# A change to a kernel

A Trainium2 kernel in raw Bass. Each change is traced through the code before it is run; then its result is given, and at the end why.

## The inputs

From the reference program:

~~~python
kernel_name = 'mk_xattn_seq_d1_seqx_r2_027cd3'
~~~

The reference program's inputs, by name, type and shape:

~~~text
x: float32 [8, 224, 512]
ctx_1024: float32 [8, 750, 512]
mask_BxS_bf0: bool [8, 224]
L0_xattn_sa_wqkv: float32 [512, 1536]
L0_xattn_sa_wproj: float32 [512, 512]
L0_xattn_sa_bproj: float32 [512]
L0_xattn_ed_wkv: float32 [512, 1024]
L0_xattn_ed_wq: float32 [512, 512]
L0_xattn_ed_wproj: float32 [512, 512]
L0_xattn_ed_bproj: float32 [512]
L0_xattn_ff_w1: float32 [512, 2048]
L0_xattn_ff_b1: float32 [2048]
L0_xattn_ff_w2: float32 [2048, 512]
L0_xattn_ff_b2: float32 [512]
L0_xattn_ln1_g: float32 [512]
L0_xattn_ln1_b: float32 [512]
L0_xattn_ln2_g: float32 [512]
L0_xattn_ln2_b: float32 [512]
L0_xattn_ln3_g: float32 [512]
L0_xattn_ln3_b: float32 [512]
~~~

## The kernel

This version passes the check below. Parts that the changes do not touch are left out, as marked.

~~~python
from contextlib import ExitStack
import concourse.bass as bass
from concourse import mybir
ALU = mybir.AluOpType
ACT = mybir.ActivationFunctionType
AX_X = mybir.AxisListType.X
F32 = mybir.dt.float32
F32R = mybir.dt.float32r
U8 = mybir.dt.uint8
P = 128
LN_EPS = 1e-5
CTX_TILES = 6
MASKED = -1e30
HI, LO = 0, 1
PASSES = ((HI, HI), (HI, LO), (LO, HI))
class WeightSplitter:
    def __init__(self, units, stage, landed, hi_done, lo_done):
        self.units, self.stage, self.landed = units, stage, landed
        self.hi_done, self.lo_done = hi_done, lo_done
    def load(self, sp, first=0, last=None):
        depth = len(self.stage)
        for n, (src, _, _) in list(enumerate(self.units))[first:last]:
            if n >= depth:
                sp.wait_ge(self.lo_done, n - depth + 1)
            sp.dma_start(self.stage[n % depth], src).then_inc(self.landed[n % depth], 16)
    def round_hi(self, act, n):
        depth = len(self.stage)
        _, dst, view = self.units[n]
        act.wait_ge(self.landed[n % depth], 16 * (n // depth + 1))
        act.copy(dst[:, HI], view(self.stage[n % depth])).then_inc(self.hi_done, 1)
    def keep_lo(self, eng, n):
        _, dst, view = self.units[n]
        eng.wait_ge(self.hi_done, n + 1)
        eng.tensor_tensor(dst[:, LO], view(self.stage[n % len(self.stage)]), dst[:, HI].bitcast(F32),
                          ALU.subtract).then_inc(self.lo_done, 1)
def stored(tile):
    return tile
def by_heads(tile):
    return tile.rearrange("p k (g j d) -> p (k g) j d", j=4, d=32)
def weight_halves(src, dst, interleave=None):
    src = src.rearrange("(k p) n -> p k n", p=P)
    if interleave is None:
        return [(src[:, 2 * h:2 * h + 2], dst[:, :, 2 * h:2 * h + 2], stored) for h in range(2)]
    return [(src[:, 2 * h:2 * h + 2],
             dst[:, :, 2 * h:2 * h + 2].rearrange("p s k (g d j) -> p s (k g) j d", g=4, d=interleave), by_heads)
            for h in range(2)]
class LayerNorm:
    def __init__(self, name, sem, sb, part, tiles, neg_half, offset):
        self.part, self.tiles, self.neg_half = part, tiles, neg_half
        self.rstd = sb(f"{name}_rstd", [part, tiles], F32, offset)
        self.var_eps = sb(f"{name}_var_eps", [part, tiles], F32, offset + 32)
        self.mean_var = sb(f"{name}_mean_var", [part, tiles, 2], F32, offset + 64)
        self.stats = sb(f"{name}_stats", [part, tiles + 1, 6], F32, offset + 64 + 32 * -(-tiles // 4))
        self.stats_done = sem(f"{name}_stats_done")
        self.aggr_done = sem(f"{name}_aggr_done")
        self.eps_done = sem(f"{name}_eps_done")
        self.rstd_done = sem(f"{name}_rstd_done")
        self.xhat_done = sem(f"{name}_xhat_done")
    def statistics(self, dve, t, src):
        dve.bn_stats(self.stats[:, t, :], src).then_inc(self.stats_done, 1)
    def variance(self, dve, r):
        n = self.tiles
        dve.wait_ge(self.stats_done, r * n + n)
        dve.memset(self.stats[:, n, :], 0.0)
        for t in range(n):
            dve.bn_aggr(self.mean_var[:, t, :], self.stats[:, t, :]).then_inc(self.aggr_done, 1)
        dve.wait_ge(self.aggr_done, r * n + n)
        dve.tensor_scalar(self.var_eps[:], self.mean_var[:, :, 1], LN_EPS, None, ALU.add).then_inc(self.eps_done, 1)
    def inverse_root(self, pool, r):
        pool.wait_ge(self.eps_done, r + 1)
        pool.tensor_tensor(self.rstd[:], self.var_eps[:], self.neg_half[0:self.part, 0:self.tiles],
                           ALU.pow).then_inc(self.rstd_done, 1)
    def normalise(self, eng, r, t, src, dst):
        if t == 0:
            eng.wait_ge(self.rstd_done, r + 1)
        eng.tensor_scalar(dst, src, self.mean_var[:, t, 0:1], self.rstd[:, t:t + 1],
                          ALU.subtract, ALU.mult).then_inc(self.xhat_done, 1)
class Banks:
    def __init__(self, plan, psum, read):
        self.psum, self.read = psum, read
        self.place, used, taken = {}, [0, 0], [-1, -1]
        keys = [self.key(item) for item in plan]
        ends = {key: n for n, key in enumerate(keys)}
        for key in keys:
            if key is not None and key not in self.place:
                bank = taken.index(min(taken))
                self.place[key] = bank, used[bank]
                used[bank] += 1
                taken[bank] = ends[key]
    @staticmethod
    def key(item):
        stage, name = item[:2]
        if stage == "sa":
            return item if name in ("Q", "K", "V", "P", "R", "Y") else None
        if name == "T":
            return item[:5]
        return item[:4] if name in ("K", "V", "E") else None
    def bank(self, key):
        return self.place[key][0]
    def wait_free(self, pe, key):
        bank, n = self.place[key]
        if n > 0:
            pe.wait_ge(self.read[bank], n)
    def wait_psum(self, eng, key):
        bank, n = self.place[key]
        eng.wait_ge(self.psum[bank], n + 1)
    def wait_read(self, eng, key):
        bank, n = self.place[key]
        eng.wait_ge(self.read[bank], n + 1)
def split_exactly(pool, one, hi, lo, src, hi_done, count):
    pool.tensor_tensor(hi, src, one[:].to_broadcast(list(src.shape)), ALU.mult).then_inc(hi_done, 1)
    pool.wait_ge(hi_done, count)
    return pool.tensor_tensor(lo, src, hi.bitcast(F32), ALU.subtract)
def product(pe, acc, lhs, rhs):
    steps = [(k, a, b) for k in range(4) for a, b in PASSES]
    for n, (k, a, b) in enumerate(steps):
        mm = pe.matmul(acc, lhs(a, k), rhs(b, k), start=n == 0, stop=n == len(steps) - 1)
    return mm
FIRST_ROUNDED = {0: (3,), 2: (4,), 3: (5,), 5: (6,), 7: (7, 8, 9), 9: (10,), 11: (11, 12, 13), 13: (14,), 15: (15,)}
NEXT_ROUNDED = {5: (0,), 7: (1,), 8: (2,), 9: (3,), 11: (4,), 13: (5,), 15: (6, 7)}
def feed_forward(nc, top, cn, at, ps, weights, ctx_tokens, x, ff_w1, ff_b1, ff_w2, ff_b2, ed_bproj, ln_params, next_weights,
                 x_cols, cols, ffn_out):
    B, T, C = x.shape
    FF = ff_w1.shape[1]
    KT, HT, CH = C // P, FF // P, FF // C
    TOK = 2 * P
    HALVES = B * T // TOK
    RING = HT // 2
    groups = [(0,)] + [(h, h + 1) for h in range(1, HALVES, 2)]
    LAST = len(groups) - 1
    tiles = [[2 * h + t for h in halves for t in range(2)] for halves in groups]
    TILES = 2 * HALVES
# ... lines 133 to 135 left out
    def sem(name):
        return top.enter_context(nc.semaphore("ff_" + name))
    def sb(name, shape, dt, offset):
        return at("ff_" + name, shape, dt, offset)
# ... lines 140 to 159 left out
    relu_done, hhi_done, hlo_done, y_done = (sem(n) for n in ("relu_done", "hhi_done", "hlo_done", "y_done"))
    y_stored = [sem(f"y_stored{i}") for i in range(2)]
    bias_ready, vec_landed, vec_psum, columns_ready = (
        sem(n) for n in ("bias_ready", "vec_landed", "vec_psum", "columns_ready"))
# ... lines 164 to 169 left out
    FFN = len(units)
# ... lines 171 to 174 left out
    def place(h):
        return slice(TOK * ((h + 1) % 2), TOK * ((h + 1) % 2) + TOK)
    def tokens(g):
        return place(0) if g == 0 else slice(0, 2 * TOK)
    def width(g):
        return TOK * len(groups[g])
    def rounded_behind(g, m):
        if g == LAST:
            return [FFN + u for u in NEXT_ROUNDED.get(m, ())]
        return FIRST_ROUNDED.get(m, ()) if g == 0 else ()
    def load_x(sp, h):
        if h > 0:
            sp.wait_ge(ln.xhat_done, 2 * h)
        sp.dma_start(xin[:], x_rows[h]).then_inc(x_landed, 16)
    def store_columns(sp, h):
        sp.wait_ge(cols_written, h + 1)
        sp.dma_start(col_halves[h], xcol).then_inc(cols_stored, 16)
    def store_result(sp, n):
        sp.wait_ge(y_done, n + 1)
        sp.dma_start(ffn_rows[n], y[:, n % 2]).then_inc(y_stored[n % 2], 16)
    def sync(sp):
        load_x(sp, 0)
# ... lines 197 to 218 left out
        sp.wait_ge(cols_stored, 16 * HALVES)
        sp.wait_ge(ws.lo_done, len(units) - 2)
        sp.dma_start(cols["tile"], x_cols[0]).then_inc(cols["landed"], 16)
    def last_store(sp):
        for n in tiles[LAST]:
            store_result(sp, n)
    def gpsimd(pool):
# ... lines 226 to 233 left out
        ln.inverse_root(pool, 0)
        pool.wait_ge(ws.lo_done, 1)
        ws.keep_lo(pool, 1)
        for g in range(len(groups)):
# ... lines 238 to 248 left out
        def prepare(h):
            for k in range(KT):
                act.wait_ge(xT_psum, KT * h + (k | 1) + 1)
                if k == 0 and h > 0:
                    act.wait_ge(cols_written, h + 1)
                act.activation(xT_f32[:, k, place(h)], ps_x[:, k], ACT.Identity, bias=cn["columns"][:, 5 * KT + k:5 * KT + k + 1],
                               scale=cn["columns"][:, 4 * KT + k:4 * KT + k + 1]).then_inc(xf_ready, 1)
# ... lines 256 to 275 left out
    def add_bias(dve, n, t):
        dve.wait_ge(y_psum, n + 1)
        if n >= 2:
            dve.wait_ge(y_stored[n % 2], 16 * (n // 2))
        dve.tensor_tensor(y[:, n % 2], ps_y[t], bias[:], ALU.add).then_inc(y_done, 1)
    def vector(dve):
        def normalise(h):
            dve.wait_ge(x_landed, 16 * h + 16)
            for t in range(2):
                ln.statistics(dve, t, xin[:, t])
            ln.variance(dve, h)
            if h > 0:
                dve.wait_ge(cols_stored, 16 * h)
            for t in range(2):
                ln.normalise(dve, h, t, xin[:, t], xhat[:, t])
        def copy_columns(h):
            dve.wait_ge(xT_psum, KT * h + KT)
            if h == 0:
                dve.wait_ge(xf_ready, KT)
            dve.tensor_copy(xcol, ps_x).then_inc(cols_written, 1)
        def split(h, tiles_of):
            for k in tiles_of:
                dve.wait_ge(xf_ready, KT * h + k + 1)
                dve.tensor_copy(xT[:, HI, k, place(h)], xT_f32[:, k, place(h)]).then_inc(xhi_done, 1)
                dve.wait_ge(xhi_done, KT * h + k + 1)
                dve.tensor_tensor(xT[:, LO, k, place(h)], xT_f32[:, k, place(h)], xT[:, HI, k, place(h)].bitcast(F32),
                                  ALU.subtract).then_inc(xlo_done, 1)
        normalise(0)
        ws.keep_lo(dve, 0)
        split(0, range(KT))
        dve.wait_ge(ws.lo_done, 2)
        ws.keep_lo(dve, 2)
        copy_columns(0)
# ... lines 309 to 331 left out
    def last_add(dve):
        for t, n in enumerate(tiles[LAST]):
            add_bias(dve, n, t)
    def result(pe, g, c, of):
        pe.wait_ge(hlo_done, HT * g + KT * c + KT)
        if g == 0:
            pe.wait_ge(ws.lo_done, split_units[2, c])
        if c == 0:
            pe.wait_ge(y_done, tiles[g][0])
# ... lines 341 to 347 left out
    def tensor(pe):
        def transposes(h):
            if h > 0:
                pe.wait_ge(xf_ready, KT * h)
                pe.wait_ge(cols_written, h)
            for k in range(KT):
                for t in range(2):
                    if k == 0:
                        pe.wait_ge(ln.xhat_done, 2 * h + t + 1)
                    mm = pe.transpose(ps_x[:, k, P * t:P * (t + 1)], xhat[:, t, P * k:P * (k + 1)], cn["ident"][:])
                mm.then_inc(xT_psum, 1)
        def hidden(g, c):
            if c == 0 and g > 0:
                pe.wait_ge(xlo_done, KT * (groups[g][-1] + 1))
            if g == 0:
                pe.wait_ge(ws.lo_done, split_units[1, c])
            for m in range(KT * c, KT * c + KT):
                i = HT * g + m
# ... lines 366 to 397 left out
    def last_result(pe):
        result(pe, LAST, CH - 1, range(len(tiles[LAST])))
        pe.wait_ge(y_done, TILES - 2)
    return Stage(sync, gpsimd, scalar, vector, tensor, last={"tensor": last_result, "vector": last_add, "sync": last_store}, done={
        "weights": (ws.lo_done, len(units)), "hidden": (hlo_done, HT * len(groups)), "results": (y_done, TILES),
        "stored_0": (y_stored[0], 8 * TILES), "stored_1": (y_stored[1], 8 * TILES)})
def xattn_kernel(nc, x, ctx_in, mask, wqkv, wproj, bproj, ed_wkv, ed_wq, ed_wproj, ed_bproj,
                 ff_w1, ff_b1, ff_w2, ff_b2, ln1_g, ln1_b, ln2_g, ln2_b, ln3_g, ln3_b, out):
    B, T, C = x.shape
    FF = ff_w1.shape[1]
    KT = C // P
    ffn_out = nc.dram_tensor("ffn_out", (B * T, C), F32, kind="Internal").ap()
    res_out = nc.dram_tensor("res_out", (B, T, C), F32, kind="Internal").ap()
    q2_out = nc.dram_tensor("q2_out", (B, 2, KT, P, T), F32, kind="Internal").ap()
    col_rows = nc.dram_tensor("x_cols", (KT, P, B * T), F32, kind="Internal").ap()
    x_cols = col_rows.rearrange("k p (b t) -> b p k t", t=T)
    with ExitStack() as top:
        cn = {
            "ident": top.enter_context(nc.sbuf_tensor("ident", [P, P], F32)),
            "columns": top.enter_context(nc.sbuf_tensor("columns", [P, 6 * KT + FF // P], F32)),
            "one": top.enter_context(nc.sbuf_tensor("one", [P, 1], F32)),
            "neg_half": top.enter_context(nc.sbuf_tensor("neg_half", [P, 8], F32)),
            "ident_ready": top.enter_context(nc.semaphore("ident_ready")),
        }
        w_a = top.enter_context(nc.sbuf_tensor("w_a", [P, 2, KT, C], F32R))
        w_b_place = nc.sbuf_base
        w_b = top.enter_context(nc.sbuf_tensor("w_b", [P, 2, KT, C], F32R))
        w_staged = nc.alloc_sbuf_tensor_at("w_staged", [P, 2, KT, C], F32, offset=w_b_place)
        ctx_tokens = top.enter_context(nc.sbuf_tensor("ctx_tokens", [P, CTX_TILES, C], F32))
        ctx_landed = top.enter_context(nc.semaphore("ctx_landed"))
        cols = {"tile": ctx_tokens[:, 0:2].rearrange("p a c -> p (a c)")[:, 0:KT * T].rearrange("p (k t) -> p k t", k=KT),
                "dram": col_rows, "landed": top.enter_context(nc.semaphore("cols_landed"))}
        base = nc.sbuf_base
        def at(name, shape, dt, offset):
            return nc.alloc_sbuf_tensor_at(name, shape, dt, offset=base + offset)
        w_c = at("w_c", [P, 2, KT, C], F32R, 22528)
        w_d = at("w_d", [P, 2, KT, C], F32R, 88064)
        ctx_ln = LayerNorm("ctx_ln", lambda n: top.enter_context(nc.semaphore(n)), at,
# ... lines 436 to 439 left out
        pair = top.enter_context(nc.psum_tensor("ps_pair", [P, 2, 512], F32))
        ps = [pair[:, 0], pair[:, 1], *(top.enter_context(nc.psum_tensor(f"ps_{i}", [P, 512], F32))[:] for i in range(2, 8))]
# ... lines 442 to 444 left out
        banks = Banks(plan, *([top.enter_context(nc.semaphore(f"acc_{n}{i}")) for i in range(2)] for n in ("psum", "read")))
        sa = self_attention(nc, top, cn, at, ps, banks, [i[1:] for i in plan if i[0] == "sa"], sa_weights, w_staged, ctx_tokens, ctx_landed,
                            ctx_ln, ctx_in, x, x_cols, cols, mask, bproj, ed_wq, ed_wkv, ff, ffn_out, res_out, q2_out)
# ... lines 448 to 451 left out
            def _(sp):
                ff.sync(sp)
                for stage, *item in plan:
                    if stage != "ff":
                        (sa if stage == "sa" else ca).sync(sp, tuple(item))
                    else:
                        ff.last["sync"](sp)
                sp.wait_ge(*ca.done["stored"])
            @block.gpsimd
            def _(pool):
                ff.gpsimd(pool)
                for stage, *item in plan:
                    if stage != "ff":
                        (sa if stage == "sa" else ca).gpsimd(pool, tuple(item))
            @block.scalar
            def _(act):
                ff.scalar(act)
                for stage, *item in plan:
                    if stage != "ff":
                        (sa if stage == "sa" else ca).scalar(act, tuple(item))
            @block.vector
            def _(dve):
                ff.vector(dve)
                for stage, *item in plan:
                    if stage != "ff":
                        (sa if stage == "sa" else ca).vector(dve, tuple(item))
                    else:
                        ff.last["vector"](dve)
            @block.tensor
            def _(pe):
                ff.tensor(pe)
                for stage, *item in plan:
                    if stage != "ff":
                        (sa if stage == "sa" else ca).tensor(pe, tuple(item))
                    else:
                        ff.last["tensor"](pe)
NEXT_CONTEXT = [-26, -31, -29]
NEXT_MEASURED = {-26: (2,), -25: (3,), -24: (4,), -23: (5,), -21: (0,), -20: (1,)}
LAST_MEASURED = 1
NEXT_NORMALISED = {-18: (0,), -17: (1,), -16: (2,), -15: (3,), -14: (4,), -13: (5,)}
STAGED_NEXT = -17
NEXT_ROUNDED_AT = [-11, -10, -9, -8]
BEFORE, BEHIND = 0, 1
def turned(m, a):
    return ("T", 0, m, a)
def turned_rest(m, a):
    return ("T_rest", 0, m, a)
def keys_of(G, a):
    return [("K", G, a, part) for part in range(2)]
def values_of(t):
    return [("V", 0, t, part) for part in range(2)]
def scores_of(first, last):
    return [("score", 0, u) for u in range(first, last)]
FIRST_IN_TURN = ("score", 0, 0)
EARLY = {
    (-12, BEHIND): [("pad",), turned(0, 0)],
    (-11, BEFORE): [turned_rest(0, 0)],
    (-11, BEHIND): [turned(1, 0)],
    (-10, BEFORE): [turned_rest(1, 0)],
    (-10, BEHIND): [turned(2, 0)],
    (-9, BEFORE): [turned_rest(2, 0)],
    (-9, BEHIND): [turned(3, 0)],
    (-8, BEFORE): [turned_rest(3, 0), ("context", 1, 0)],
    (-8, BEHIND): [turned(0, 1)],
    (-7, BEFORE): [turned_rest(0, 1)],
    (-7, BEHIND): [turned(1, 1)],
    (-6, BEFORE): [turned_rest(1, 1)],
    (-6, BEHIND): [turned(2, 1)],
    (-5, BEFORE): [turned_rest(2, 1)],
    (-5, BEHIND): [turned(3, 1)],
    (-4, BEFORE): [turned_rest(3, 1), ("context", 1, 1)],
    (-4, BEHIND): keys_of(0, 0),
    (-3, BEHIND): [("K_rest", 0, 0)],
    (1, BEHIND): keys_of(0, 1),
    (2, BEHIND): [("K_rest", 0, 1)],
    (6, BEFORE): [("queries", 0), *values_of(0)],
    (7, BEFORE): values_of(1),
    (11, BEHIND): keys_of(1, 0),
    (12, BEHIND): [("K_rest", 1, 0), ("statistics", 1, 0), ("statistics", 1, 1)],
    (13, BEHIND): [*keys_of(1, 1), ("statistics", 1, 2), ("statistics", 1, 3)],
    (15, BEHIND): [("K_rest", 1, 1), ("statistics", 1, 4), ("statistics", 1, 5), ("queries", 1), ("ones",), ("weights",)],
}
def plan_attention(B):
    other = plan_cross_attention(B)
    start = other.index(FIRST_IN_TURN)
    early = [item for slot in EARLY.values() for item in slot]
    assert set(early) >= set(other[:start])
    items = []
    for item in plan_self_attention(B):
        if item[0] == "other_stage":
            items += [("ca",) + o for o in EARLY.get(item[1:], ())]
        else:
            items.append(("sa",) + item)
    behind = items.index(("sa", "T_split", 0, 1)) + 1
    items[behind:behind] = [("ff", "last")]
    return items + [("ca",) + o for o in other[start:]]
class Stage:
    def __init__(self, sync, gpsimd, scalar, vector, tensor, last=None, done=None):
        self.sync, self.gpsimd, self.scalar, self.vector, self.tensor = sync, gpsimd, scalar, vector, tensor
        self.last = last
        self.done = done
    def wait(self, eng, *names):
        for name in names:
            what, n = self.done[name]
            if name in ("outputs", "queries", "values"):
                what.wait_psum(eng, n)
            else:
                eng.wait_ge(what, n)
LAG = 2
ROUNDED = "TRQKY"
FILLS = {0: [("Y", -2, 1)], 1: [("Y", -2, 2)], 2: [("V", 0, 0)], 3: [("V", 0, 1)], 4: [("Y", -2, 3)], 5: [("P", -1, 0)],
         6: [("Q", 1, 0)], 7: [("P", -1, 1)], 8: [("K", 1, 0)], 9: [("Q", 1, 1)], 10: [("K", 1, 1)], 11: [("Q", 1, 2)],
         12: [("K", 1, 2), ("R", -1, 0)], 13: [("Q", 1, 3), ("R", -1, 1)], 14: [("K", 1, 3)], 15: [("Y", -1, 0)]}
LAST_FILLS = {0: [("Y", -2, 3)], 4: [("P", -1, 0)], 5: [("P", -1, 1)],
              10: [("R", -1, 0), ("R", -1, 1)], 12: [("Y", -1, 0)], 13: [("Y", -1, 1)], 14: [("Y", -1, 2), ("Y", -1, 3)]}
LAST_BATCH_FILLS = {0: [("Y", -2, 1)], 1: [("Y", -2, 2)], 2: [("V", 0, 0)], 3: [("V", 0, 1)], 4: [("Y", -2, 3)], 5: [("P", -1, 0)],
                    6: [("P", -1, 1)], 11: [("R", -1, 0)], 12: [("R", -1, 1)], 13: [("Y", -1, 0)], 14: [("Y", -1, 1)], 15: [("Y", -1, 2)]}
Y_WEIGHTS = [3, 5]
FIRST_FILLS = {0: [("Q", 0, 2)], 1: [("K", 0, 2)], 2: [("Q", 0, 3)], 3: [("K", 0, 3)]}
def plan_self_attention(B):
    def after(name, b, m):
        read = [] if name == "P" else [(name + "_read", b, m)]
        rest = {"P": [("P_add", b, m)], "V": [], "R": [("R_split", b, m)]}.get(name, [("split", name, b, m)])
        if (name, m) == ("P", 1):
            rest += [("variance", b), ("finish", b)]
        if (name, m) == ("Y", 3):
            rest.append(("store_queries", b))
        return read, rest
# ... lines 580 to 590 left out
    for n in range(slots):
# ... lines 592 to 602 left out
        G = (n - LAG - 4) // 4
# ... lines 604 to 643 left out
        left = n - 16 * B
        if left in NEXT_ROUNDED_AT:
            u = NEXT_ROUNDED_AT.index(left)
            items.append(("round_next", u))
            rests[n + 1].append(("keep_next", u))
# ... lines 649 to 652 left out
        if b >= B - 1:
            items.append(("other_stage", n - 16 * B, BEHIND))
    return items
def self_attention(nc, top, cn, at, ps, banks, plan, w, w_staged, ctx_tokens, ctx_landed, ctx_ln, ctx_in, x, x_cols, cols, mask, bproj,
                   ed_wq, ed_wkv, ff, ffn_out, res_out, q2_out):
    B, T, C = x.shape
    KT = C // P
    H, HD, GH = 16, 32, 4
    TQ = T // 2
    SCALE = float(C) ** -0.5
    STACK = {"Q": (HI, LO, HI), "K": (HI, HI, LO)}
    KS = 3 * HD
    STACKED = 16 * 3
    TILES = 3
    def sem(name):
        return top.enter_context(nc.semaphore("sa_" + name))
    def sb(name, shape, dt, offset):
        return at("sa_" + name, shape, dt, offset)
# ... lines 671 to 708 left out
    tile_read = [sem(f"tile_read{i}") for i in range(TILES)]
    fin_done, res_stored, y_stored = sem("fin_done"), sem("res_stored"), sem("y_stored")
    wy_units = weight_halves(ed_wq, wy)
    ws = WeightSplitter(wy_units, [ctx_tokens[:, 2:4], ctx_tokens[:, 4:6]], [sem(f"w_landed{i}") for i in range(2)], sem("w_hi"), sem("w_lo"))
    ws_next = WeightSplitter(weight_halves(ed_wkv[:, 0:C], w["q"], HD) + weight_halves(ed_wkv[:, C:2 * C], w["k"]),
                             [w_staged[:, half, 2 * h:2 * h + 2] for half in (HI, LO) for h in range(2)],
                             [sem(f"wn_landed{i}") for i in range(4)], sem("wn_hi"), sem("wn_lo"))
# ... lines 716 to 725 left out
    def bank(item):
        return banks.bank(("sa",) + item)
    def wait_psum(eng, item):
        banks.wait_psum(eng, ("sa",) + item)
    def wait_read(eng, item):
        banks.wait_read(eng, ("sa",) + item)
    def wait_tile_read(eng, item):
        i, n = tile[item]
        eng.wait_ge(tile_read[i], n + 1)
    def wait_tile_free(eng, item):
        i, n = tile[item]
        if n > 0:
            eng.wait_ge(tile_read[i], n)
    def f_tile(item):
        t = f32[:, tile[item][0]]
        return t[:, 0:2 * T].rearrange("p (k t) -> p k t", k=2) if item[0] in "TR" else t[:, 0:T]
    def rounded(item, half):
        name, b, m = item
        if name in ("T", "R"):
            return (xT if name == "T" else rT)[:, half, 2 * m:2 * m + 2, :]
        return yT[:, half, m, :] if name == "Y" else rows[:, "QK".index(name), half, m % 2, :]
    ffn_tokens = ffn_out.rearrange("(b t) c -> b t c", b=B)
    def tokens(a, b):
        return a[b].rearrange("(t p) c -> p t c", p=TQ)
    def load_mask(sp, b):
        sp.dma_start(mask_u8[:], mask[b].partition_broadcast(TQ)).then_inc(mask_landed, 16)
    def load_residual(sp, b):
        sp.dma_start(res[:], tokens(x, b)).then_inc(res_landed, 16)
    def load_ffn(sp, b):
        sp.dma_start(fin[:], tokens(ffn_tokens, b)).then_inc(fin_landed, 16)
    def sync(sp, item):
        name = item[0]
        if name == "start":
            ff.wait(sp, "hidden")
            load_mask(sp, 0)
            ff.wait(sp, "weights")
            ws.load(sp)
        if name == "stage_next":
            wait_psum(sp, ("K", B - 1, KT - 1))
            ws_next.load(sp)
        if name == "load_columns":
            b = item[1]
# ... lines 768 to 780 left out
        if name == "load_residual":
            if item[1] == 0:
                ff.wait(sp, "stored_0", "stored_1")
                sp.dma_start(bias[:], bproj.partition_broadcast(TQ)).then_inc(bias_landed, 16)
            else:
# ... lines 786 to 788 left out
        if name == "store":
            b = item[1]
            sp.wait_ge(fin_done, b + 1)
            sp.dma_start(tokens(res_out, b), fin[:]).then_inc(res_stored, 16)
        if name == "load_ffn":
            if item[1] > 0:
                sp.wait_ge(res_stored, 16 * item[1])
            load_ffn(sp, item[1])
        if name == "store_queries":
            b = item[1]
            wait_tile_read(sp, ("Y", b, KT - 1))
            for half in (HI, LO):
                sp.dma_start(q2_out[b, half].rearrange("k p t -> p k t"), yT[:, half].bitcast(F32))\
                    .then_inc(y_stored, 16)
        if name == "next_context":
            part = item[1]
            if part == 0:
                sp.wait_ge(t_read, 2 * B)
            else:
                sp.wait_ge(ws.lo_done, 2)
            sp.dma_start(ctx[:, 2 * part:2 * part + 2],
                         ctx_in[0].rearrange("(p t) c -> p t c", t=CTX_TILES)[:, 2 * part:2 * part + 2])\
                .then_inc(first_landed[part], 16)
    def gpsimd(pool, item):
        name = item[0]
        if name == "start":
            ff.wait(pool, "hidden")
            pool.memset(causal[:], 0.0).then_inc(causal_ready, 1)
            pool.wait_ge(causal_ready, 1)
# ... lines 818 to 820 left out
        if name == "split":
            _, n, b, m = item
            wait_read(pool, item[1:])
            G = KT * b + m
            if n in "QK" and G >= 2:
                pool.wait_ge(stacked[n][(G - 2) % KT], STACKED * ((G - 2) // KT + 1))
            if n == "Y" and m == 0 and b > 0:
                pool.wait_ge(y_stored, 32 * b)
            split_exactly(pool, cn["one"], rounded(item[1:], HI), rounded(item[1:], LO), f_tile(item[1:]),
                          hi_done, hi_count[item[1:]]).then_inc(tile_read[tile[item[1:]][0]], 1)
# ... lines 831 to 846 left out
        if name == "keep_next":
            ws_next.keep_lo(pool, item[1])
        if name == "next_statistics" and item[1] == LAST_MEASURED:
            ctx_ln.inverse_root(pool, 0)
# ... lines 851 to 858 left out
    def scalar(act, item):
# ... lines 860 to 869 left out
        if name == "sums_read":
            G = item[1]
            act.wait_ge(o_psum, G + 1)
            act.copy(rinv_T[:, G % 2], ps_o[G % 2][:, T:2 * T]).then_inc(rinvT_done, 1)
        if name == "scale_hi":
            G = item[1]
# ... lines 876 to 881 left out
        if name == "round_next":
            if item[1] == 0:
                wait_psum(act, ("Q", B - 1, KT - 1))
            if item[1] >= 2:
                act.wait_ge(ws_next.lo_done, item[1] - 1)
            ws_next.round_hi(act, item[1])
        if name == "T":
            _, b, m = item
# ... lines 890 to 920 left out
    def vector(dve, item):
# ... lines 922 to 943 left out
        if name == "recip":
            G = item[1]
# ... lines 946 to 950 left out
        if name == "scale":
            G = item[1]
# ... lines 953 to 957 left out
        if name == "scale_lo":
            G = item[1]
# ... lines 960 to 1003 left out
    def tensor(pe, item):
# ... lines 1005 to 1027 left out
        if name == "value":
            G = item[1]
# ... lines 1030 to 1032 left out
            else:
                ff.wait(pe, "results")
            pe.wait_ge(recip_done, G + 1)
            for q in range(2):
# ... lines 1037 to 1041 left out
            for kt, out_cols, cols_of in ((0, slice(0, T), slice(0, T)), (1, slice(TQ, T), slice(T, T + TQ))):
                for j in range(GH):
                    h = GH * g + j
                    mm = pe.matmul(o[HD * j:HD * (j + 1), out_cols], v[:, kt, HD * h:HD * (h + 1)],
                                   probT[0:TQ, h % 8, cols_of], start=kt == 0, stop=kt == 1)
            mm.then_inc(o_psum, 1)
        if name not in ("Q", "K", "V", "P", "R", "Y"):
            return
        _, b, m = item
        a = ps_acc[bank(item)]
        banks.wait_free(pe, ("sa",) + item)
        if name == "R":
            if m == 0:
                pe.wait_ge(ln2.xhat_done, 2 * (b + 1))
            for k in range(2):
                for t in range(2):
                    mm = pe.transpose(a[:, T * k + TQ * t:T * k + TQ * (t + 1)],
                                      rhat[:, t, P * (2 * m + k):P * (2 * m + k + 1)], ident)
        elif name in ("Q", "K", "Y"):
            src, wt = (rT, wy) if name == "Y" else (xT, w[name.lower()])
            if m == 0 and name != "K":
                for half in range(2):
                    wait_tile_read(pe, ("R" if name == "Y" else "T", b, half))
            mm = product(pe, a[:, 0:T], lambda c, k: wt[:, c, k, P * m:P * (m + 1)],
                         lambda c, k: src[:, c, k, :])
        else:
            src, wt = (xT, w["v"]) if name == "V" else (oT, w["p"])
            if name == "P" and m == 0:
                pe.wait_ge(olo_done, KT * (b + 1))
            mm = product(pe, a[0:TQ, :], lambda c, k: src[:, c, k, TQ * m:TQ * (m + 1)],
                         lambda c, k: wt[:, c, k, :])
        mm.then_inc(banks.psum[bank(item)], 1)
    return Stage(sync, gpsimd, scalar, vector, tensor, done={
                     "outputs": (banks, ("sa", "P", B - 1, 1)), "queries": (banks, ("sa", "Y", B - 1, KT - 1)),
                     "values": (banks, ("sa", "V", B - 1, 1)), "masked": (masks_ready, B),
                     "query_stacks": (stacked["Q"][KT - 1], STACKED * B), "key_stacks": (stacked["K"][KT - 1], STACKED * B), "maxima": (max_done, H * B), "probabilities": (probT_done, H * B),
                     "scaled": (of_done, KT * B), "value_products": (o_psum, KT * B), "results": (fin_done, B),
                     "results_stored": (res_stored, 16), "queries_stored": (y_stored, 32)})
SLOTS = 12
NORMALISE = (1, 3, 5, 7, 9, 10)
LAST_D = 4
LAST_E = {0: ((5, 2, 1, 0), (6, 2, 1, 1), (8, 2, 1, 2), (9, 2, 1, 3)),
          1: ((5, 1, 0, 0), (6, 1, 1, 0)),
          2: ((5, 1, 0, 1), (6, 1, 1, 1), (8, 1, 0, 2), (9, 1, 1, 2)),
          3: ((7, 1, 0, 3), (7, 1, 1, 3))}
VECTOR_SUMS = {3: (2,), 2: (1, 2), 1: (1,)}
STATISTICS = ((0, 5), (0, 7), (0, 9), (0, 11), (1, 0), (1, 1))
def plan_cross_attention(B):
    NG = 4 * B
    items, late = [], []
    for s in range(-1, NG + 4):
        g, b = s % 4, s // 4
        fill = {i: [] for i in range(SLOTS)}
        def put(slots, item, there):
            for part, i in enumerate(slots):
                if there:
                    fill[i].append(item + (part,))
        keys, now = 0 <= s < NG, 0 <= b < B
        if g == 0:
            put((0, 0, 1, 1), ("E", b - 2, 0), 0 <= b - 2 < B - 1)
            put((2, 3), ("K", s, 0), keys)
            put((4, 5), ("K", s, 1), keys)
            put((7, 9), ("V", b, 0), now)
        elif g == 1:
            put((0, 1), ("K", s, 0), keys)
            put((2, 3), ("K", s, 1), keys)
            put((4, 5), ("V", b, 1), now and b > 0)
            put((6, 6, 7, 7), ("E", b - 2, 1), 0 <= b - 2 < B - 2)
            put((8, 9), ("V", b, 2), now)
        elif g == 2:
            put((0, 1), ("K", s, 0), keys)
            put((2, 3), ("K", s, 1), keys)
            put((5, 6), ("V", b, 3), now)
            put((8, 9), ("V", b, 4), now)
        else:
# ... lines 1117 to 1122 left out
        for i, c, m, part in LAST_E.get(s - NG, ()):
# ... lines 1124 to 1164 left out
def score_numbers(plan):
    users = [item for item in plan if item[0] in ("score", "M")]
    return {item: n for n, item in enumerate(users)}
def cross_attention(nc, top, cn, at, ps, banks, plan, wk, wv, ctx_tile, ctx_landed, ln, sa, ctx_in, ed_wproj, res_out, q2_out,
                    out):
    B, T, C = out.shape
    J = ctx_in.shape[1]
    KT = C // P
    HD, GH = 32, 4
    H = C // HD
    TQ = T // 2
    NT = CTX_TILES
    JT = J // NT
    JH = J // 2
    JP = JH + 1
    STACK_Q, STACK_K = (HI, LO, HI), (HI, HI, LO)
    KS = 3 * HD
    KM = KS + 2
    STACKED_K, STACKED_Q, STACKED_M = 16 * 3, 16 * 3, 16 * 2
    UNITS, SCORES, PAIRS, SUMS, XT = 12, 16, 3, 5, 8
    def sem(name):
        return top.enter_context(nc.semaphore("ca_" + name))
    def sb(name, shape, dt, offset):
        return at("ca_" + name, shape, dt, offset)
# ... lines 1189 to 1218 left out
    def acc_of(*product):
        return ps_acc[banks.bank(("ca",) + product)]
    def acc_psum(*product):
        return banks.psum[banks.bank(("ca",) + product)]
    def acc_read(*product):
        return banks.read[banks.bank(("ca",) + product)]
    def wait_acc_psum(eng, *product):
        banks.wait_psum(eng, ("ca",) + product)
    def wait_acc_read(eng, *product):
        banks.wait_read(eng, ("ca",) + product)
    def tokens(a, b):
        return a[b].rearrange("(t p) c -> p t c", p=TQ)
    def context_low(eng, b, m, a):
        wait_acc_read(eng, "T", b, m, a)
        eng.tensor_tensor(xT[:, LO, m, a, 0:JH], xT_f32[:, m, a, 0:JH],
                          xT[:, HI, m, a, 0:JH].bitcast(F32), ALU.subtract).then_inc(xlo_done, 1)
    def sums_of(G, pair):
        return SUMS * G + 2 * pair + 1
    def by_vector(G, u):
        return u // GH in VECTOR_SUMS.get(KT * B - G, ())
    def sync(sp, item):
        name = item[0]
        if name == "weights":
            sa.wait(sp, "queries")
            wp_rows = ed_wproj.rearrange("(k p) n -> p k n", p=P)
            sp.dma_start(wp_tiles[0][:], wp_rows[:, 0:3]).then_inc(wp_landed, 16)
            sp.dma_start(wp_tiles[1][:], wp_rows[:, 3:KT]).then_inc(wp_landed, 16)
        if name == "queries":
            G = item[1]
            b, g = G // KT, G % KT
            if G == 0:
                sa.wait(sp, "outputs", "scaled")
            if g == 0:
                what, n = sa.done["queries_stored"]
                sp.wait_ge(what, n * (b + 1))
            if b > 0:
# ... lines 1255 to 1258 left out
        if name == "K_rest" and item[2] == 1:
            G = item[1]
# ... lines 1261 to 1263 left out
            if G == 0:
                sa.wait(sp, "value_products", "maxima")
            if G >= KT:
                sp.wait_ge(p_psum, UNITS * (G - KT + 1))
# ... lines 1268 to 1270 left out
        if name == "M":
            G = item[1]
# ... lines 1273 to 1282 left out
        if name == "result":
            b = item[1]
            if b > 0:
                sp.wait_ge(out_stored, 16 * b)
            what, n = sa.done["results_stored"]
            sp.wait_ge(what, n * (b + 1))
            if b == 0:
                what, n = sa.done["queries_stored"]
                sp.wait_ge(what, n * B)
            sp.dma_start(res[:], tokens(res_out, b)).then_inc(res_landed, 16)
# ... lines 1293 to 1301 left out
    def gpsimd(pool, item):
        name = item[0]
        if name == "pad":
            sa.wait(pool, "values", "query_stacks", "key_stacks")
            pool.memset(xT[:, :, :, :, JH:JP].bitcast(F32), 0.0).then_inc(constants_ready, 1)
            pool.wait_ge(constants_ready, 1)
        if name == "ones":
            what, n = sa.done["queries_stored"]
            pool.wait_ge(what, n * B)
            sa.wait(pool, "maxima", "value_products")
            pool.memset(ones[:], 1.0).then_inc(constants_ready, 1)
            pool.wait_ge(constants_ready, 2)
            pool.memset(k_stack[KS:KM].bitcast(F32), 1.0).then_inc(constants_ready, 1)
            pool.wait_ge(constants_ready, 3)
        if name == "sum" and not by_vector(*item[1:]):
# ... lines 1317 to 1319 left out
            if G == 0 and pair == 0:
                what, n = sa.done["results_stored"]
                pool.wait_ge(what, n * B)
            pool.wait_ge(exp_done, UNITS * G + u + 1)
# ... lines 1324 to 1335 left out
    def scalar(act, item):
        name = item[0]
        if name == "prob":
# ... lines 1339 to 1344 left out
            if (G, u) == (0, 0):
                sa.wait(act, "results")
                what, n = sa.done["queries_stored"]
                act.wait_ge(what, n * B)
            act.activation(probT[u // GH][0:JT, u % GH].rearrange("p a t -> p (a t)"),
# ... lines 1350 to 1356 left out
        if name == "M":
# ... lines 1358 to 1361 left out
            else:
                what, count = sa.done["queries_stored"]
                act.wait_ge(what, count * B)
            act.copy(mrow[:, HI], ps_s[n % 3][0:GH, 0:T]).then_inc(mhi_done, 1)
# ... lines 1366 to 1380 left out
        if name == "T":
            _, b, m, a = item
            if (b, m, a) == (0, 0, 0):
                sa.wait(act, "values", "masked", "query_stacks", "key_stacks")
            act.activation(xT[:, HI, m, a, 0:JH], acc[:, 0:JH], ACT.Identity,
                           bias=cn["columns"][:, 3 * KT + m:3 * KT + m + 1],
# ... lines 1387 to 1390 left out
    def vector(dve, item):
# ... lines 1392 to 1408 left out
        if name == "negate":
            G = item[1]
# ... lines 1411 to 1429 left out
        if name == "D":
            G = item[1]
# ... lines 1432 to 1435 left out
            if G == 0:
                what, n = sa.done["results_stored"]
                dve.wait_ge(what, n * B)
            parts = 2 if G == KT * B - 1 else 1
            for i in range(parts):
# ... lines 1441 to 1443 left out
                dve.tensor_tensor(oT[b % 2][:, g, t], ps_o[:, t], oT[b % 2][:, g, t], ALU.mult).then_inc(o_read, 1)
        if name == "K_rest":
            _, G, a = item
            dve.wait_ge(khi_done, 2 * G + a + 1)
# ... lines 1448 to 1457 left out
    def half_product(pe, part, acc, lhs, rhs):
        for k in (2 * part, 2 * part + 1):
            for i, (a, b) in enumerate(PASSES):
                mm = pe.matmul(acc, lhs(a, k), rhs(b, k), start=(k, i) == (0, 0), stop=(k, i) == (3, 2))
        return mm
    def tensor(pe, item):
        name = item[0]
        if name == "prob":
            _, G, u = item
            n, h, pair = UNITS * G + u, GH * (G % KT) + u % GH, u // GH
            if n == 0:
                sa.wait(pe, "maxima")
                pe.wait_ge(constants_ready, 3)
            if u == 0:
# ... lines 1472 to 1480 left out
        if name == "score":
# ... lines 1482 to 1487 left out
            if n == 0:
                sa.wait(pe, "probabilities", "scaled")
            if n >= 3:
                pe.wait_ge(s_read, n - 2)
# ... lines 1492 to 1497 left out
            if pair == 0:
                if G > 0:
                    pe.wait_ge(o_read, G)
            wait_acc_read(pe, "V", b, 2 * pair + 1)
            for i in range(2):
                t = 2 * pair + i
                for j in range(GH):
                    h = GH * (G % KT) + j
                    mm = pe.matmul(ps_o[HD * j:HD * (j + 1), 0:T], v[b % 2][:, t, HD * h:HD * (h + 1)],
                                   probT[pair][0:JT, j, i], start=t == 0, stop=t == NT - 1)
            mm.then_inc(value_done, 1)
        if name == "M":
            G, n = item[1], s_place[item]
            pe.wait_ge(neg_done, G + 1)
            if n >= 3:
                pe.wait_ge(s_read, n - 2)
            for q in range(2):
                mm = pe.transpose(ps_s[n % 3][0:GH, TQ * q:TQ * (q + 1)], negmax[:, q], ident[0:TQ, 0:TQ])
            mm.then_inc(s_psum, 1)
        if name == "D":
            G = item[1]
            own = range(2) if G == KT * B - 1 else ()
            pe.wait_ge(partial_done, SUMS * (G + 1) - len(own))
            for j in range(GH):
                terms = [partial[:, j]] + [probT[PAIRS - 1][0:JT, j, i] for i in own]
                for n, term in enumerate(terms):
                    mm = pe.matmul(ps_o[HD * j:HD * (j + 1), T:2 * T], ones[:], term, start=n == 0, stop=n == len(terms) - 1)
            mm.then_inc(d_psum, 1)
        if name not in ("K", "V", "T", "E"):
            return
        product = item if name == "T" else item[:3]
        acc = acc_of(*product)
        if name == "T" or item[-1] == 0:
            banks.wait_free(pe, ("ca",) + product)
        if name == "K":
            _, G, a, part = item
            b, g = G // KT, G % KT
            if (g, part) == (0, 0):
                pe.wait_ge(xlo_done, XT * b + XT // 2 * (a + 1))
                pe.wait_ge(constants_ready, 1)
            mm = half_product(pe, part, acc[:, 0:JP], lambda c, k: wk[:, c, k, P * g:P * (g + 1)],
                              lambda c, k: xT[:, c, k, a, :])
        if name == "V":
            _, b, t, part = item
            mm = half_product(pe, part, acc[0:JT, :],
                              lambda c, k: xT[:, c, k, t // 3, JT * (t % 3):JT * (t % 3 + 1)],
                              lambda c, k: wv[:, c, k, :])
        if name == "T":
            _, b, m, a = item
            if m == 0:
                pe.wait_ge(ln.xhat_done, NT * b + NT // 2 * (a + 1))
            for t in range(3):
                mm = pe.transpose(acc[:, JT * t:JT * (t + 1)], xs[:, 3 * a + t, P * m:P * (m + 1)],
                                  ident[0:JT, 0:JT])
        if name == "E":
            _, b, m, part = item
            if (b, m, part) == (0, 0, 0):
                pe.wait_ge(wp_landed, 32)
            if m == 0:
                pe.wait_ge(o_read, KT * b + part + 1)
            elif (b, part) == (B - 1, KT - 1):
                pe.wait_ge(o_read, KT * B + 1)
            mm = pe.matmul(acc[0:TQ, :], oT[b % 2][:, part, TQ * m:TQ * (m + 1)], wp[part],
                           start=part == 0, stop=part == KT - 1)
        if name == "T" or item[-1] == (3 if name == "E" else 1):
            mm.then_inc(acc_psum(*product), 1)
    return Stage(sync, gpsimd, scalar, vector, tensor, done={"stored": (out_stored, 16 * (B + 1))})
_PRE = "L0_xattn_"
_INS = ["x", "ctx_1024", "mask_BxS_bf0"] + [_PRE + n for n in (
    "sa_wqkv", "sa_wproj", "sa_bproj", "ed_wkv", "ed_wq", "ed_wproj", "ed_bproj", "ff_w1", "ff_b1", "ff_w2", "ff_b2",
    "ln1_g", "ln1_b", "ln2_g", "ln2_b", "ln3_g", "ln3_b")]
def kernel(**inputs):
    import numpy as _np
    import concourse.bacc as _bacc
    from concourse import mybir as _mybir
    from concourse.bass_utils import run_bass_kernel_spmd as _run
    nc = _bacc.Bacc("TRN2", target_bir_lowering=False, num_devices=1)
    arrays, args = {}, []
    for name in _INS:
        a = _np.ascontiguousarray(inputs[name])
        arrays[f"in_{name}_dram"] = a
        args.append(nc.dram_tensor(f"in_{name}_dram", a.shape, _mybir.dt.from_np(a.dtype), kind="ExternalInput").ap())
    out = nc.dram_tensor("out_0_dram", inputs["x"].shape, _mybir.dt.float32, kind="ExternalOutput").ap()
# ... lines 1581 to 1584 left out
~~~

## The check

Each version is built for the chip and then run in the instruction-level simulator with its race detector on. The run must end, and the outputs must be finite and agree with the reference within bounds. A version can fail by a data race, a semaphore race, a deadlock, NaN or inf, wrong values, a read of memory that it has not written, or a refusal by the build. The simulator fills memory that was never written with NaN and refuses most reads of bytes that still belong to an earlier tile.

## Change 1, to the kernel above

~~~diff
--- before.py
+++ after.py
@@ -490,7 +490,7 @@
 LAST_MEASURED = 1
 NEXT_NORMALISED = {-18: (0,), -17: (1,), -16: (2,), -15: (3,), -14: (4,), -13: (5,)}
 STAGED_NEXT = -17
-NEXT_ROUNDED_AT = [-11, -10, -9, -8]
+NEXT_ROUNDED_AT = [-4, -3, -2, -1]
 BEFORE, BEHIND = 0, 1
 def turned(m, a):
     return ("T", 0, m, a)
@@ -504,7 +504,8 @@
     return [("score", 0, u) for u in range(first, last)]
 FIRST_IN_TURN = ("score", 0, 0)
 EARLY = {
-    (-12, BEHIND): [("pad",), turned(0, 0)],
+    (-14, BEHIND): [("pad",)],
+    (-12, BEHIND): [turned(0, 0)],
     (-11, BEFORE): [turned_rest(0, 0)],
     (-11, BEHIND): [turned(1, 0)],
     (-10, BEFORE): [turned_rest(1, 0)],
@@ -520,10 +521,10 @@
     (-5, BEFORE): [turned_rest(2, 1)],
     (-5, BEHIND): [turned(3, 1)],
     (-4, BEFORE): [turned_rest(3, 1), ("context", 1, 1)],
-    (-4, BEHIND): keys_of(0, 0),
-    (-3, BEHIND): [("K_rest", 0, 0)],
-    (1, BEHIND): keys_of(0, 1),
-    (2, BEHIND): [("K_rest", 0, 1)],
+    (1, BEHIND): keys_of(0, 0),
+    (2, BEHIND): [("K_rest", 0, 0)],
+    (3, BEHIND): keys_of(0, 1),
+    (4, BEHIND): [("K_rest", 0, 1)],
     (6, BEFORE): [("queries", 0), *values_of(0)],
     (7, BEFORE): values_of(1),
     (11, BEHIND): keys_of(1, 0),
@@ -1076,7 +1077,7 @@
                      "values": (banks, ("sa", "V", B - 1, 1)), "masked": (masks_ready, B),
                      "query_stacks": (stacked["Q"][KT - 1], STACKED * B), "key_stacks": (stacked["K"][KT - 1], STACKED * B), "maxima": (max_done, H * B), "probabilities": (probT_done, H * B),
                      "scaled": (of_done, KT * B), "value_products": (o_psum, KT * B), "results": (fin_done, B),
-                     "results_stored": (res_stored, 16), "queries_stored": (y_stored, 32)})
+                     "results_stored": (res_stored, 16), "key_weights": (ws_next.lo_done, 2), "value_weights": (ws_next.lo_done, 4), "queries_stored": (y_stored, 32)})
 SLOTS = 12
 NORMALISE = (1, 3, 5, 7, 9, 10)
 LAST_D = 4
@@ -1532,6 +1533,8 @@
         if name == "K":
             _, G, a, part = item
             b, g = G // KT, G % KT
+            if (G, a, part) == (0, 0, 0):
+                sa.wait(pe, "key_weights")
             if (g, part) == (0, 0):
                 pe.wait_ge(xlo_done, XT * b + XT // 2 * (a + 1))
                 pe.wait_ge(constants_ready, 1)
@@ -1539,6 +1542,8 @@
                               lambda c, k: xT[:, c, k, a, :])
         if name == "V":
             _, b, t, part = item
+            if (b, t, part) == (0, 0, 0):
+                sa.wait(pe, "value_weights")
             mm = half_product(pe, part, acc[0:JT, :],
                               lambda c, k: xT[:, c, k, t // 3, JT * (t % 3):JT * (t % 3 + 1)],
                               lambda c, k: wv[:, c, k, :])
~~~

### Trace

1. The hunks, in order.
   - `NEXT_ROUNDED_AT` goes from -11..-8 to -4..-1. This moves `round_next` (ACT) and `keep_next` (Pool), which write `w["q"]` and `w["k"]` from `w_staged`.
   - `("pad",)` moves from (-12, BEHIND) to (-14, BEHIND). It is a Pool memset of column `JH:JP` of the cross xT, incrementing `constants_ready`.
   - `keys_of(0, 0)` moves from -4 to 1, its `K_rest` from -3 to 2, `keys_of(0, 1)` from 1 to 3, and its `K_rest` from 2 to 4. The two shared accumulator banks are touched.
   - `done` gains `"key_weights": (ws_next.lo_done, 2)` and `"value_weights": (ws_next.lo_done, 4)`.
   - PE gains a wait before K (0,0,0) and one before V (0,0,0).

2. Rounding positions. `left = n - 16 * B` gives n = 16B-4..16B-1 for u = 0..3, and `rests[n + 1]` receives `keep_next` in slots -3, -2, -1 and 0. Is `rests[16B]` inside the loop? EARLY uses slot 15 and the kernel before the change passes with it, so slots run past 16B. No index falls outside.

3. Weight buffers. `stage_next` waits for the psum of `("K", B - 1, KT - 1)` before loading `w_staged`, which lies at `w_b_place`. Units 0 and 1 go to `w["q"]`: ACT at u = 0 waits for Q (B-1, KT-1) and then for `landed` >= 16. Units 2 and 3 go to `w["k"]`, whose readers finished before staging. If `w["k"]` is `w_b`, the HI half of unit 2 overwrites the stage of unit 0, and `act.wait_ge(ws_next.lo_done, item[1] - 1)` asks for 1; at u = 3 it asks for 2. These waits move with the item, and the four stages are distinct, so later rounding leaves them unconsumed for longer and nothing reloads them (4 units, depth 4). Closed.

4. Rounding cycle. ACT u = 2 in slot -2 needs `keep_next` 0, queued on Pool in slot -3. Pool there waits for `hi_done` >= 1, which ACT gives in slot -4. ACT u = 3 in slot -1 needs lo 1, in Pool slot -2, with `hi_done` >= 2 from ACT slot -3. Every wait points backwards in plan order, so no cycle.

5. Weights before products. Formerly the rounding preceded the T_rest items, so `xlo_done` could have carried the order. Now T_rest runs at -11..-4, before most of `keep_next`, so `pe.wait_ge(xlo_done, ...)` does not cover the weights. Does something else? K (0,0,0) executes `sa.wait(pe, "key_weights")`, lo_done >= 2. `keep_lo` waits `hi_done >= n + 1` before each increment, so both halves of units 0 and 1 are complete. K part 0 reads k = 0,1 and part 1 reads k = 2,3, which are units 0 and 1. K (0,1), and every later K, follows on the PE queue. V (0,0,0) waits lo_done >= 4, covering units 2 and 3. That `wk` is `w["q"]` is in omitted call lines, but the units list puts `ed_wkv[:, 0:C]` there. All lo increments come from Pool's `keep_next`, in order, so no other increments can meet either wait.

6. Names. `Stage.wait` treats only "outputs", "queries" and "values" as bank waits; "key_weights" and "value_weights" fall to `eng.wait_ge(what, n)`. `ws_next` is defined in `self_attention` and `sa` is a parameter of `cross_attention`. PE waits at slots 1 and 6, and its increments are queued by slot 0. Legal and reachable.

7. Does the earlier pad deadlock Pool? It waits for "values": V (B-1, 1). LAST_BATCH_FILLS puts V0 in slot 2 and V1 in slot 3 of the last batch, which are left = -14 and -13. Pool therefore stands at a wait whose producer is queued one slot later on PE; this is a genuine forward wait, unlike at -12.
   - Bank for V1: the preceding products are Y1 (-16), Y2 (-15), V0 (-14). V1 takes the bank of Y2 and needs its read.
   - The read of Y2 needs an f32 tile of three. The rounded sequence before it is K3 (-18), Y0 (-17), Y1 (-16), so it needs the split of K3, queued on Pool well ahead of -14.
   - GpSimd has no PSUM access, as the Trainium skill's PSUM page states, so bank reads come from ACT or DVE.
   - PE's value item falls where (n-6) % 4 = 0, i.e. slot -14, ahead of pad; the next is -10.
   - P (B-2, 0), which waits `olo_done`, is in slot -11, after V1.
   
   The scores and transposes in slot -13 rest on omitted lines. No printed Pool item queued after pad feeds V1.

8. The stack waits in pad. Q3 and K3 of the last batch are computed at -19 and -18, and their splits and stacking DMAs are queued before -14. `query_stacks` and `key_stacks` ask for STACKED * B, met by work already queued.

9. Is pad's write safe two slots sooner? The pad column may lie over self-attention tiles (offsets omitted). Pad still waits for the same three facts: last V product, Q stacks, K stacks. ACT's first T waits for those plus "masked". Does the lack of "masked" matter now? Mask B-1 must serve the scores starting at slot -16, so its production is queued ahead of -14 as well as of -12; its engine is omitted. The memset writes only `JH:JP` while ACT writes `0:JH`, and K reads both after `constants_ready` >= 1 and `xlo_done`.

10. Banks after the move. Around slot 0: Y3 (slot 0), K(0,0) (1), K(0,1) (3), P0 (4), P1 (5). `taken.index(min(taken))` alternates, so P0 gets the bank of K(0,0) and P1 that of K(0,1). `wait_free` for P0 needs K(0,0) read, whose K_rest is at slot 2. P1 at slot 5 needs K(0,1), whose K_rest is at slot 4. Both precede. `Banks` is rebuilt from the same plan, so counts match, and both parts of each K stay adjacent, so no other key splits a group.

11. SP at K_rest (0,1), slot 4, waits for "value_products" and "maxima". The last value, G = 4B-1, is at n = 16B+2, i.e. slot 2. The wait was level with it before and is now behind it, so it is easier. `("queries", 0)` is still at slot 6, after it. Key evacuations move later only, so reuse of self-attention memory by them is not advanced, and K (1,0) remains at slot 11.

12. `plan_attention` asserts that the early set covers `other[:start]`. The same items remain, none dropped; the order K, K_rest, queries, score is kept. The closing index `("sa", "T_split", 0, 1)` is unaffected.

13. Weighing. The lost implicit order on the weights is replaced by explicit waits before the first readers. The riskiest access is pad's memset at -14, with its forward wait on V (B-1, 1); it is ordered by `sa.wait(pool, "values", "query_stacks", "key_stacks")`, and PE's path to V1 needs only earlier Pool work as far as the printed lines show. The residual doubt is a hang there through omitted lines. The forecast is a pass.

Verdict before the run: it passes the check (chance of passing: 84 in 100).

### Result

The version passed the check. It also gave the right result on a Trainium2 chip.

## Why change 1 passed

A near version failed with a data race:

~~~text
RaceCondition: Single-core race (core 0)
READ(w_b) without proper synchronization with prior op WRITE(w_b) which is Pool instruction #323, but this READ is only synchronized with Pool instructions through #320.
Prior Instruction I-1888 :  PL TensorTensor wait:S[sa_wn_hi]>=4 out=[dt.float32r@w_b_set+3072:[[4096, 128], [1, 1024]]] in=[dt.float32@w_staged_49_set+3072:[[4096, 128], [1, 1024]], dt.float32@w_b_set+1024:[[4096, 128], [1, 1024]]] op=AluOpType.subtract  update:S[sa_wn_lo]++1
[cut]
~~~

From that version to this one:

~~~diff
--- before.py
+++ after.py
@@ -1078,5 +1078,5 @@
                      "query_stacks": (stacked["Q"][KT - 1], STACKED * B), "key_stacks": (stacked["K"][KT - 1], STACKED * B), "maxima": (max_done, H * B), "probabilities": (probT_done, H * B),
                      "scaled": (of_done, KT * B), "value_products": (o_psum, KT * B), "results": (fin_done, B),
-                     "results_stored": (res_stored, 16), "queries_stored": (y_stored, 32)})
+                     "results_stored": (res_stored, 16), "key_weights": (ws_next.lo_done, 2), "value_weights": (ws_next.lo_done, 4), "queries_stored": (y_stored, 32)})
 SLOTS = 12
 NORMALISE = (1, 3, 5, 7, 9, 10)
@@ -1534,4 +1534,6 @@
             _, G, a, part = item
             b, g = G // KT, G % KT
+            if (G, a, part) == (0, 0, 0):
+                sa.wait(pe, "key_weights")
             if (g, part) == (0, 0):
                 pe.wait_ge(xlo_done, XT * b + XT // 2 * (a + 1))
@@ -1541,4 +1543,6 @@
         if name == "V":
             _, b, t, part = item
+            if (b, t, part) == (0, 0, 0):
+                sa.wait(pe, "value_weights")
             mm = half_product(pe, part, acc[0:JT, :],
                               lambda c, k: xT[:, c, k, t // 3, JT * (t % 3):JT * (t % 3 + 1)],
~~~

The easiest place to break is the first cross-attention V product. With `NEXT_ROUNDED_AT = [-4, -3, -2, -1]`, the four `keep_next` items sit in slots -3 to 0. The last T_rest item is at -4, so PE's wait on `xlo_done` cannot stand for the low halves of the weights.

The near version, without the new waits, shows the result. Pool instruction #323 waits `S[sa_wn_hi]>=4` and writes `w_b_set+3072`. A row is 2 x 4 x 512 = 4096 elements, so 3072 is the LO half at k = 2, 3: unit 3, the last. A read of `w_b` was ordered only through Pool #320. The reader is cut off; it is likely V part 1 on PE, which reads k = 2, 3.

Here `sa.wait(pe, "value_weights")` asks for `ws_next.lo_done` >= 4 ahead of that product. The count of 4 is reached by unit 3's own completion increment, and later V products follow on the same PE queue. `"key_weights"`, value 2, covers units 0 and 1 in the same way before the first K. The message names no race on those units, so no run shows that this wait was needed.

The rule comes from the message and the code: a cross-engine read must be synchronized through its writer's instruction; here a wait that reaches that writer's increment does it.

The trace in hindsight. is followed by the deciding step. Step 5 decided it: it saw that `xlo_done` does not order the weights and found both explicit waits. One phrase there is false: T_rest runs "before most of `keep_next`". T_rest spans -11 to -4 and the four `keep_next` items take -3 to 0, so it precedes all four. Its "Formerly the rounding preceded the T_rest items" is also too broad: `keep_next` took -10 to -7, among the T_rest items. It preceded only the later ones: unit 1 at -9 came before T_rest (3, 0) at -8, and unit 3 at -7 before T_rest (3, 1) at -4. Step 3's conditional "If `w["k"]` is `w_b`" is confirmed by the message. Steps 7, 8, 9 and 11 leaned on left-out planning or engine lines; the pass settles that pad's wait at -14 does not hang, and the simulator reported no race on its memset. The chip run gave the right result. No run shows that the key wait was needed.

To carry over. When producers of weights move later than the items whose semaphore used to imply them, check that the first reader of each buffer waits for the count of the last unit it reads.
